# A change to a kernel

A Trainium2 kernel in Tile. Each change is traced through the code before it is run; then its result is given, and at the end why.

## The inputs

The reference program's inputs, by name, type and shape:

~~~text
L0_attn_a_x: float32 [4, 1024, 256]
L0_attn_a_kernel: float32 [3, 16, 256, 64]
L0_attn_a_WO: float32 [1, 1024, 256]
L0_attn_b_w_down_q: float32 [128, 256]
L0_attn_b_w_down_kv: float32 [128, 256]
L0_attn_b_w_up_q: float32 [1024, 128]
L0_attn_b_w_up_k: float32 [1024, 128]
L0_attn_b_w_up_v: float32 [1024, 128]
L0_attn_b_w_out: float32 [256, 1024]
L0_attn_b_ln_scale: float32 [256]
L0_attn_b_ln_bias: float32 [256]
L0_ffn_w1: float32 [256, 1024]
L0_ffn_b1: float32 [1024]
L0_ffn_w2: float32 [1024, 256]
L0_ffn_b2: float32 [256]
~~~

## The kernel

This version passes the check below.

~~~python
from contextlib import ExitStack
import concourse.bass as bass
import concourse.tile as tile
from concourse import mybir
from concourse.bass import ts
from concourse.masks import make_identity
from concourse._compat import with_exitstack
F32 = mybir.dt.float32
AF = mybir.ActivationFunctionType
ALU = mybir.AluOpType
AX = mybir.AxisListType
PSUM = bass.MemoryType.PSUM
P = 128
B, S, D = 4, 1024, 256
H, DH = 16, 64
F = 1024
NC = D // P
NT = S // P
NF = F // P
QB = 512
NQB = S // QB
TQ = QB // P
SQ = 32
NG = P // SQ
HB = 2
NHB = NT // HB
LAG = 4
NK = 2 * NT + 1
SENT = NG * HB * NK * SQ
POOL_DMA = 5
EPS = 1e-5
@with_exitstack
def hybrid_block_kernel(
    ctx: ExitStack,
    tc: tile.TileContext,
    x, wqkv_a, wo_a, wdq, wdkv, wuq, wuk, wuv, wo_b, ln_s, ln_b, w1, b1, w2, b2,
    rope_cos, rope_sin, out,
):
    nc = tc.nc
    ctx.enter_context(tc.manual_schedule())
    const = ctx.enter_context(tc.tile_pool(name="const", bufs=1))
    small = ctx.enter_context(tc.tile_pool(name="small", bufs=6))
    ps_sc = ctx.enter_context(tc.tile_pool(name="ps_sc", bufs=3, space=PSUM))
    ps_mm = ctx.enter_context(tc.tile_pool(name="ps_mm", bufs=2, space=PSUM))
    pool = lambda name, bufs: ctx.enter_context(tc.tile_pool(name=name, bufs=bufs))
    pp, tp, ptp, otp, tmp = pool("p", 2), pool("T", 2), pool("pT", 2), pool("oT", 1), pool("tmp", 1)
    lowp, highp, xnp, rp = pool("low", 2), pool("high", 2), pool("xn", 1), pool("rope", 2)
    qkp, vp, wp, wop = pool("qk", 2), pool("v", 2), pool("wp", 2), pool("wo", 2)
    xv = x.rearrange("(b t p) d -> b p t d", p=P, t=NT)
    ov = out.rearrange("(b t p) d -> b p t d", p=P, t=NT)
    xs = [const.tile([P, NT, D], F32, tag=f"x{b}", name=f"x{b}") for b in range(B)]
    for h in range(NQB):
        nc.sync.dma_start(xs[0][:, ts(h, TQ), :], xv[0, :, ts(h, TQ), :])
    ident = const.tile([P, P], F32, name="ident")
    make_identity(nc, ident)
    eps = const.tile([P, 1], F32, name="eps")
    nc.vector.memset(eps, EPS)
    b1_sb = const.tile([P, NF], F32, name="b1_sb")
    lns_sb = const.tile([P, NC], F32, name="lns_sb")
    lnb_sb = const.tile([P, NC], F32, name="lnb_sb")
    w1_sb = const.tile([P, NC, F], F32, name="w1_sb")
    w2_sb = const.tile([P, NF, D], F32, name="w2_sb")
    b2_sb = const.tile([P, D], F32, name="b2_sb")
    wd_sb = const.tile([P, 2, NC, P], F32, name="wd_sb")
    cos_sb = const.tile([P, S], F32, name="cos_sb")
    sin_sb = const.tile([P, S], F32, name="sin_sb")
    def load_rest():
        for b in range(1, B):
            nc.sync.dma_start(xs[b], xv[b])
        nc.gpsimd.dma_start(w1_sb, w1.rearrange("(c p) f -> p c f", p=P))
        nc.gpsimd.dma_start(w2_sb, w2.rearrange("(c p) d -> p c d", p=P))
        nc.gpsimd.dma_start(b2_sb, b2.partition_broadcast(P))
        for i, w in enumerate((wdq, wdkv)):
            nc.gpsimd.dma_start(wd_sb[:, i], w.rearrange("(c p) r -> p c r", p=P))
        for j in range(2):
            nc.gpsimd.dma_start(cos_sb[j * DH : (j + 1) * DH, :], rope_cos)
            nc.gpsimd.dma_start(sin_sb[j * DH : (j + 1) * DH, :], rope_sin)
        nc.gpsimd.dma_start(b1_sb, b1.rearrange("(c p) -> p c", p=P))
        nc.gpsimd.dma_start(lns_sb, ln_s.rearrange("(c p) -> p c", p=P))
        nc.gpsimd.dma_start(lnb_sb, ln_b.rearrange("(c p) -> p c", p=P))
    def scaling(name, blocks, again=False):
        where = {}
        for b, qb in blocks:
            for t in range(TQ):
                where[b, qb * TQ + t] = len(where)
        m = len(where)
        mv = const.tile([P, m, 2], F32, name=f"{name}_mv")
        rstd = const.tile([P, m], F32, name=f"{name}_rstd")
        shift = const.tile([P, m], F32, name=f"{name}_shift")
        more = const.tile([P, m], F32, name=f"{name}_more") if again else None
        def measure(b, t):
            stats = small.tile([P, 6], F32, tag="stats", name="stats")
            nc.vector.bn_stats(stats, xs[b][:, t, :])
            nc.vector.bn_aggr(mv[:, where[b, t], :], stats)
        def finish():
            nc.scalar.activation(rstd, mv[:, :, 1], AF.Sqrt, bias=eps)
            nc.vector.reciprocal(rstd, rstd)
            if again:
                nc.vector.tensor_mul(more, mv[:, :, 1], rstd)
                nc.vector.tensor_mul(more, more, rstd)
                nc.scalar.activation(more, more, AF.Sqrt, bias=eps)
                nc.vector.reciprocal(more, more)
            nc.vector.tensor_mul(shift, mv[:, :, 0], rstd)
            nc.vector.tensor_scalar_mul(shift, shift, -1.0)
        def get(b, t):
            i = slice(where[b, t], where[b, t] + 1)
            return shift[:, i], rstd[:, i], more[:, i] if again else None
        return measure, finish, {k: (lambda k=k: get(*k)) for k in where}
    def standardize(dst, src, shift, rstd):
        nc.scalar.activation(dst, src, AF.Identity, scale=rstd, bias=shift)
    def transposed(dst, src, c, affine=None):
        tr = ps_mm.tile([P, TQ, P], F32, tag="mm", name="tr")
        for t in range(TQ):
            nc.tensor.transpose(tr[:, t, :], src[:, t, ts(c, P)], ident)
        trf = tr.rearrange("p t q -> p (t q)")
        if affine is None:
            nc.scalar.copy(dst[:, c, :], trf)
        else:
            nc.scalar.activation(
                dst[:, c, :], trf, AF.Identity,
                scale=affine[0][:, c : c + 1], bias=affine[1][:, c : c + 1],
            )
    def paired(out, parts, first=True, last=True):
        for i, (lhsT, rhs) in enumerate(parts):
            for j in range(2):
                nc.tensor.matmul(
                    out[ts(j, DH)], lhsT[:, ts(j, DH)], rhs[j],
                    start=(first and i == 0), stop=(last and i == len(parts) - 1),
                )
    def attention(prep_batch, prep_pair, wo):
        pairs = [(b, pr) for b in range(B) for pr in range(NF)]
        steps = [(g, qs) for g in range(len(pairs)) for qs in range(NT)]
        n = len(steps)
        pieces, first = {}, []
        tiles, wos = {}, {}
        def load_out(g):
            wos[g] = wop.tile([P, D], F32, tag="wo", name="wo")
            nc.gpsimd.dma_start(wos[g], wo[ts(pairs[g][1], P), :])
        for g, (b, pr) in enumerate(pairs):
            for k, f in prep_batch(b) if pr == 0 else ():
                first.append(f) if g == 0 else pieces.setdefault(NT * g - 4 * NT + k, []).append(f)
            tiles[g], load, work = prep_pair(b, pr)
            if g < 2:
                first.insert(g, load)
            else:
                pieces.setdefault(NT * g - NT - 4, []).append(load)
            pieces.setdefault(NT * g - 1, []).append(lambda g=g: load_out(g))
            for k, f in work:
                first.append(f) if g == 0 else pieces.setdefault(NT * g - NT + k, []).append(f)
        av = {}
        sc, probs, total, T, pT, oT = {}, {}, {}, {}, {}, {}
        def scores(s):
            g, qs = steps[s]
            qT, kT = tiles[g]["qT"], tiles[g]["kT"]
            for j in range(2):
                sc[s, j] = ps_sc.tile([P, S], F32, tag="sc", name="sc")
            for m in range(S // 512):
                for j in range(2):
                    rows = slice(j * DH, (j + 1) * DH)
                    nc.tensor.matmul(
                        sc[s, j][:, ts(m, 512)], qT()[rows, ts(qs, P)], kT()[rows, ts(m, 512)],
                        start=True, stop=True,
                    )
        def exponentials(s, j):
            if j == 0:
                probs[s] = pp.tile([P, NK, NG, SQ], F32, tag="p", name="p")
                total[s] = small.tile([P, 2], F32, tag="total", name="total")
            nmax = small.tile([P, 1], F32, tag="nmax", name="nmax")
            nc.vector.tensor_reduce(nmax, sc[s, j], AX.X, ALU.max, negate=True)
            nc.scalar.activation(
                probs[s][:, ts(j, NT)].rearrange("p k c i -> p (k c i)"), sc.pop((s, j)), AF.Exp,
                bias=nmax, accum_out=total[s][:, j : j + 1],
            )
        def invert(s):
            t = total.pop(s)
            nc.vector.reciprocal(t, t)
            nc.scalar.copy(
                probs[s][:, 2 * NT].rearrange("p (j c) i -> p j (c i)", j=2),
                t.unsqueeze(2).to_broadcast([P, 2, DH]),
            )
        def turn(s):
            h, q = divmod(s, HB)
            if q == 0:
                T[h] = tp.tile([P, SENT], F32, tag="T", name="T").rearrange(
                    "p (c q k i) -> p c q k i", c=NG, q=HB, k=NK
                )
            nc.vector.transpose(
                T[h][:, :, q, :, :].rearrange("p c k i -> p k c i"), probs.pop(s)
            )
        squares = [(a, c) for a in range(NG) for c in range(NG)]
        def send(h, engine, which):
            if h not in pT:
                pT[h] = ptp.tile([P, SENT], F32, tag="pT", name="pT").rearrange(
                    "p (a q k i) -> p a q k i", a=NG, q=HB, k=NK
                )
            for a, c in which:
                engine.dma_start(pT[h][ts(c, SQ), a], T[h][ts(a, SQ), c])
        def weigh(h, part):
            v = tiles[HB * h // NT]["v"]()
            if part == 0:
                av[h] = ps_mm.tile([P, HB * P], F32, tag="mm", name="av")
            half = range(part * NT // 2, (part + 1) * NT // 2)
            paired(
                av[h], [(v[:, k], [pT[h][:, :, :, j * NT + k, :] for j in range(2)]) for k in half],
                first=(part == 0), last=(part == 1),
            )
            if part == 1:
                got = tmp.tile([P, HB * P], F32, tag="sums", name="sums")
                nc.scalar.copy(got, av.pop(h))
                oT[h] = otp.tile([P, HB * P], F32, tag="oT", name="oT")
                nc.gpsimd.tensor_tensor(
                    oT[h].rearrange("p (q a i) -> p a q i", a=NG, i=SQ),
                    got.rearrange("p (a q i) -> p a q i", a=NG, i=SQ),
                    pT.pop(h)[:, :, :, 2 * NT, :],
                    op=ALU.mult,
                )
        def project(h):
            g, t0 = divmod(HB * h, NT)
            b, pr = pairs[g]
            po = ps_mm.tile([P, HB, D], F32, tag="mm", name="po")
            for t in range(HB):
                paired(po[:, t, :], [(oT[h][:, ts(t, P)], [wos[g]] * 2)])
            oT.pop(h)
            got = tmp.tile([P, HB, D], F32, tag="tmp", name="got")
            nc.scalar.copy(got, po)
            xd = xs[b][:, t0 : t0 + HB, :]
            nc.gpsimd.tensor_add(xd, xd, got)
        def steps_with(others):
            for k, f in others:
                pieces.setdefault(k, []).append(f)
            for s in range(-1, n + LAG + 1):
                h, part = divmod(s - LAG, HB)
                ahead = 0 <= s + 1 < n
                if 0 <= s < n:
                    invert(s)
                if ahead:
                    scores(s + 1)
                    exponentials(s + 1, 0)
                if part == 0 and 0 <= s // HB - 1 < n // HB:
                    send(s // HB - 1, nc.gpsimd, squares[len(squares) - POOL_DMA :])
                    T.pop(s // HB - 1)
                if part == 0 and 0 <= h - 1 < n // HB:
                    project(h - 1)
                if 0 <= h < n // HB:
                    weigh(h, part)
                if ahead:
                    exponentials(s + 1, 1)
                if 0 <= s < n:
                    turn(s)
                if part == 1 and 0 <= s < n:
                    send(s // HB, nc.sync, squares[: len(squares) - POOL_DMA])
                for f in pieces.get(s, ()):
                    f()
        return first, steps_with
    blocks = [(b, qb) for b in range(B) for qb in range(NQB)]
    class Rows:
        def __init__(self, name, sets, again=False):
            self.finish, self.get, self.by = [], {}, {}
            for i, which in enumerate(sets):
                measure, finish, get = scaling(f"{name}{i}", which, again)
                self.finish.append(finish)
                self.get.update(get)
                self.by.update({k: measure for k in get})
        def measure(self, n, t):
            b, t = blocks[n][0], blocks[n][1] * TQ + t
            self.by[b, t](b, t)
        def factors(self, n, t):
            return self.get[blocks[n][0], blocks[n][1] * TQ + t]()
    def ffn(rows, store):
        xn, hT, gT, po = {}, {}, {}, {}
        def normed(n):
            b, qb = blocks[n]
            xn[n] = xnp.tile([P, TQ, D], F32, tag="xn", name="xn")
            for t in range(TQ):
                xt = xs[b][:, qb * TQ + t, :]
                standardize(xn[n][:, t, :], xt, *rows.factors(n, t)[:2])
                nc.gpsimd.tensor_add(xt, xt, b2_sb)
        def turned(n):
            hT[n] = lowp.tile([P, NC, QB], F32, tag="low", name="hT")
            for c in range(NC):
                transposed(hT[n], xn[n], c)
        def up(n, f):
            if f == 0:
                gT[n] = tp.tile([P, SENT], F32, tag="T", name="gT")[
                    :, : NF * QB
                ].rearrange("p (f q) -> p f q", f=NF)
            ph = ps_sc.tile([P, QB], F32, tag="sc", name="ph")
            for c in range(NC):
                nc.tensor.matmul(
                    ph, w1_sb[:, c, ts(f, P)], hT[n][:, c, :],
                    start=(c == 0), stop=(c == NC - 1),
                )
            nc.scalar.activation(gT[n][:, f, :], ph, AF.Gelu, bias=b1_sb[:, f : f + 1])
        def down(n, t):
            b, qb = blocks[n]
            if t % 2 == 0:
                po[n] = ps_mm.tile([P, 2, D], F32, tag="mm", name="po")
            for f in range(NF):
                nc.tensor.matmul(
                    po[n][:, t % 2, :], gT[n][:, f, ts(t, P)], w2_sb[:, f, :],
                    start=(f == 0), stop=(f == NF - 1),
                )
            if t % 2:
                t0 = qb * TQ + t - 1
                xd = xs[b][:, t0 : t0 + 2, :]
                nc.vector.tensor_add(xd, xd, po[n])
                if store:
                    nc.sync.dma_start(ov[b, :, t0 : t0 + 2, :], xd)
        return normed, turned, up, down
    def ffn_between(rows, store, n_steps, nxt=None, prologue=(), ramp=None):
        normed, turned, up, down = ffn(rows, store)
        prologue = list(prologue)
        n = n_steps
        ends = [(n - 20 + i, lambda i=i: rows.measure(i // TQ, i % TQ)) for i in range(2 * TQ)]
        ends += [(n - 2, lambda: rows.finish[0]()), (n - 2, lambda: normed(0)), (n - 1, lambda: turned(0))]
        ends += [(n - 1 + (0, 0, 0, 1, 2, 2, 3, 3)[f], lambda f=f: up(0, f)) for f in range(NF)]
        ends += [(n, lambda: normed(1))]
        ends += [(n + 1, lambda m=m, t=t: rows.measure(m, t)) for m in range(2, 6) for t in range(TQ)]
        ends += [(n + 2, lambda: rows.finish[1]()), (n + 3, lambda: turned(1)), (n + 4, lambda: down(0, 0))]
        def rest():
            for t in range(1, TQ):
                down(0, t)
            for m in range(1, len(blocks)):
                for f in range(NF):
                    up(m, f)
                    if f == 1 and m + 1 < len(blocks):
                        normed(m + 1)
                    if f == 2 and m == 1:
                        for i in range(2 * TQ):
                            rows.measure(6 + i // TQ, i % TQ)
                    if f == 3 and nxt:
                        for t in range(TQ):
                            nxt.measure(m - 1, t) if m <= 6 else None
                    if f == 4 and m == 3:
                        rows.finish[2]()
                        if nxt:
                            nxt.finish[0]()
                    for _ in range((0, 0, 0, 0, 1, 1, 2, 2)[m]):
                        if prologue:
                            prologue.pop(0)()
                if m + 1 < len(blocks):
                    turned(m + 1)
                    for t in range(TQ):
                        down(m, t)
            while prologue:
                prologue.pop(0)()
            if nxt:
                nxt.finish[1]()
            else:
                for t in range(TQ):
                    down(len(blocks) - 1, t)
        last = [(t - 1, lambda t=t: down(len(blocks) - 1, t)) for t in range(TQ)]
        if nxt:
            last += [
                (12 + 2 * i, lambda i=i: nxt.measure(6 + i // TQ, i % TQ)) for i in range(2 * TQ)
            ] + [(30, lambda: nxt.finish[2]())]
        return ends, rest, last
    def layer_a():
        scale_a = 1.0 / (DH * DH * H)
        hTs = {}
        rows = Rows("a", (blocks[:1], blocks[1:2], blocks[2:]))
        def batch_a(b):
            work = []
            for qb in range(NQB):
                k = {}
                def straight(t, b=b, k=k, qb=qb):
                    if t == 0 and b == 0:
                        for i in range(TQ):
                            rows.measure(qb, i)
                        rows.finish[qb]()
                    if t == 0:
                        k["xn"] = xnp.tile([P, TQ, D], F32, tag="xn", name="xn")
                    standardize(
                        k["xn"][:, t, :], xs[b][:, qb * TQ + t, :],
                        *rows.factors(NQB * b + qb, t)[:2],
                    )
                def turned(c, b=b, k=k, qb=qb):
                    if c == 0:
                        p, tag = ((lowp, "low"), (highp, "high"))[qb]
                        hTs[b, qb] = p.tile([P, NC, QB], F32, tag=tag, name="hT")
                    transposed(hTs[b, qb], k["xn"], c)
                work += [(10 * qb + t, lambda t=t, f=straight: f(t)) for t in range(TQ)]
                work += [(10 * qb + 5 + 2 * c, lambda c=c, f=turned: f(c)) for c in range(NC)]
            return work
        def pair_a(b, pr):
            made = {}
            def load():
                w = made["w"] = wp.tile([P, 3, NC, P], F32, tag="w", name="w")
                for i in (1, 0, 2):
                    nc.gpsimd.dma_start(
                        w[:, i], wqkv_a[i, :, ts(pr, P)].rearrange("(c p) f -> p c f", p=P)
                    )
            def qk(i, qb):
                name = ("qT", "kT")[i]
                if qb == 0:
                    made[name] = qkp.tile([P, S], F32, tag=name, name=name)
                pq = ps_mm.tile([P, QB], F32, tag="mm", name="pq")
                paired(pq, [
                    (made["w"][:, i, c, :], [hTs[b, qb][:, c, :]] * 2) for c in range(NC)
                ])
                dst = made[name][:, ts(qb, QB)]
                if i == 0:
                    nc.scalar.mul(dst, pq, scale_a)
                else:
                    nc.scalar.copy(dst, pq)
            def values(m):
                if m == 0:
                    made["v"] = vp.tile([P, NT, P], F32, tag="v", name="v")
                pv = ps_mm.tile([P, 2, P], F32, tag="mm", name="pv")
                for t in range(2):
                    qb, tt = divmod(2 * m + t, TQ)
                    paired(pv[:, t, :], [
                        (hTs[b, qb][:, c, ts(tt, P)], [made["w"][:, 2, c, :]] * 2)
                        for c in range(NC)
                    ])
                nc.scalar.copy(made["v"][:, ts(m, 2), :], pv)
            work = [(5 - 4 * i + 2 * qb, lambda i=i, qb=qb: qk(i, qb)) for i in (1, 0) for qb in range(NQB)]
            work += [(5 + 2 * m, lambda m=m: values(m)) for m in range(NT // 2)]
            return {name: lambda name=name: made[name] for name in ("qT", "kT", "v")}, load, work
        later = [(4 + i, lambda i=i: rows.measure(2 + i // TQ, i % TQ)) for i in range(6 * TQ)]
        later += [(4 + 6 * TQ, lambda: rows.finish[2]())]
        first, steps = attention(batch_a, pair_a, wo_a)
        return first, lambda others: steps(later + others)
    def layer_b(rows):
        scale_b = 1.0 / 8.0
        cs = {}
        def batch_b(b):
            work = []
            for qb in range(NQB):
                k = {}
                def first(t, b=b, k=k, qb=qb):
                    if t == 0:
                        if b:
                            k["x1"] = xnp.tile([P, TQ, D], F32, tag="xn", name="x1")
                        else:
                            k["x1"] = ptp.tile([P, SENT], F32, tag="pT", name="x1")[
                                :, : TQ * D
                            ].rearrange("p (t d) -> p t d", t=TQ)
                    xt = xs[b][:, qb * TQ + t, :]
                    standardize(k["x1"][:, t, :], xt, *rows.factors(NQB * b + qb, t)[:2])
                    nc.gpsimd.tensor_add(xt, xt, k["x1"][:, t, :])
                def second(t, b=b, k=k, qb=qb):
                    x1 = k["x1"][:, t, :]
                    nc.scalar.mul(x1, x1, rows.factors(NQB * b + qb, t)[2])
                def turned(c, k=k):
                    if c == 0:
                        k["hT"] = lowp.tile([P, NC, QB], F32, tag="low", name="hT")
                    transposed(k["hT"], k["x1"], c, affine=(lns_sb, lnb_sb))
                def down(i, k=k, qb=qb):
                    if qb == 0:
                        cs[b, i] = highp.tile([P, NC, QB], F32, tag="high", name=f"c{i}").rearrange(
                            "p c q -> p (c q)"
                        )
                    pc = ps_mm.tile([P, QB], F32, tag="mm", name="pc")
                    paired(pc, [(wd_sb[:, i, c, :], [k["hT"][:, c, :]] * 2) for c in range(NC)])
                    nc.scalar.copy(cs[b, i][:, ts(qb, QB)], pc)
                work += [(10 * qb + t, lambda t=t, f=first: f(t)) for t in range(TQ)]
                work += [(10 * qb + t + 2, lambda t=t, f=second: f(t)) for t in range(TQ)]
                work += [(10 * qb + 7 + 2 * c, lambda c=c, f=turned: f(c)) for c in range(NC)]
                work += [(3 * NT + 1 - 2 * i, lambda i=i, f=down: f(i)) for i in range(2)]
            return work
        def pair_b(b, pr):
            made = {}
            def load():
                w = made["w"] = wp.tile([P, 3, NC, P], F32, tag="w", name="w")[:, :, 0, :]
                for i, up in enumerate((wuq, wuk, wuv)):
                    nc.gpsimd.dma_start(w[:, i], up[:, ts(pr, P)])
            def qk(i, qb):
                pq = ps_mm.tile([P, QB], F32, tag="mm", name="pq")
                paired(pq, [(made["w"][:, i, :], [cs[b, i][:, ts(qb, QB)]] * 2)])
                straight = rp.tile([P, QB], F32, tag="straight", name="straight")
                made[i, qb] = straight
                nc.scalar.mul(straight, pq, (scale_b, 1.0)[i])
            def rotate(i, qb):
                name, cols = ("qT", "kT")[i], ts(qb, QB)
                if qb == 0:
                    made[name] = qkp.tile([P, S], F32, tag=name, name=name)
                straight, dst = made[i, qb], made[name][:, cols]
                nc.gpsimd.tensor_mul(dst, straight, cos_sb[:, cols])
                nc.gpsimd.tensor_mul(straight, straight, sin_sb[:, cols])
                for r in range(2):
                    nc.gpsimd.dma_start(dst[r::2], straight[1 - r :: 2], accum_op=ALU.add)
            def values(qb):
                if qb == 0:
                    made["v"] = vp.tile([P, NT, P], F32, tag="v", name="v")
                pv = ps_mm.tile([P, TQ, P], F32, tag="mm", name="pv")
                for t in range(TQ):
                    lhsT = cs[b, 1][:, ts(qb * TQ + t, P)]
                    paired(pv[:, t, :], [(lhsT, [made["w"][:, 2, :]] * 2)])
                nc.scalar.copy(made["v"][:, ts(qb, TQ), :], pv)
            work = []
            for i in (1, 0):
                for qb in range(NQB):
                    k = 3 - 4 * i + 2 * qb
                    work += [(k, lambda i=i, qb=qb: qk(i, qb))]
                    work += [(k + 1, lambda i=i, qb=qb: rotate(i, qb))]
            work += [(5 + 2 * qb, lambda qb=qb: values(qb)) for qb in range(NQB)]
            return {name: lambda name=name: made[name] for name in ("qT", "kT", "v")}, load, work
        return attention(batch_b, pair_b, wo_b)
    n_steps = B * NF * NT
    sets = (blocks[:2], blocks[2:6], blocks[6:])
    first_a, steps_a = layer_a()
    rows_b = Rows("b", sets, again=True)
    first_b, steps_b = layer_b(rows_b)
    end_a, rest_a, ramp_b = ffn_between(Rows("f", sets), False, n_steps, rows_b, first_b)
    end_b, rest_b, _ = ffn_between(Rows("g", sets), True, n_steps)
    for f in first_a[:2]:
        f()
    load_rest()
    for f in first_a[2:]:
        f()
    steps_a(end_a)
    rest_a()
    steps_b(ramp_b + end_b)
    rest_b()
def _rope_tables():
    import numpy as np
    base = 10000.0
    inv_freq = 1.0 / base ** (np.arange(0, DH, 2, dtype=np.float32) / DH)
    freqs = np.outer(np.arange(S, dtype=np.float32), inv_freq)
    cos = np.concatenate([np.cos(freqs), np.cos(freqs)], -1)[:, ::2]
    sin = np.concatenate([np.sin(freqs), np.sin(freqs)], -1)[:, ::2]
    cos = np.repeat(cos.T, 2, axis=0)
    sin = np.repeat(sin.T, 2, axis=0)
    sin[1::2] *= -1.0
    return cos.astype(np.float32), sin.astype(np.float32)
def kernel(**inputs):
    import numpy as np
    import concourse.bacc as bacc
    from concourse.bass_utils import run_bass_kernel_spmd
    given = {k: np.asarray(v) for k, v in inputs.items()}
    a, b, f = "L0_attn_a_", "L0_attn_b_", "L0_ffn_"
    cos, sin = _rope_tables()
    laid = {
        "x": given[a + "x"].reshape(B * S, D),
        "wqkv_a": given[a + "kernel"].transpose(0, 2, 1, 3).reshape(3, D, F),
        "wo_a": given[a + "WO"][0].reshape(DH, H, D).transpose(1, 0, 2).reshape(F, D),
        "wdq": given[b + "w_down_q"].T,
        "wdkv": given[b + "w_down_kv"].T,
        "wuq": given[b + "w_up_q"].T,
        "wuk": given[b + "w_up_k"].T,
        "wuv": given[b + "w_up_v"].T,
        "wo_b": given[b + "w_out"].T,
        "ln_s": given[b + "ln_scale"],
        "ln_b": given[b + "ln_bias"],
        "w1": given[f + "w1"],
        "b1": given[f + "b1"],
        "w2": given[f + "w2"],
        "b2": given[f + "b2"],
        "rope_cos": cos,
        "rope_sin": sin,
    }
    nc = bacc.Bacc("TRN2", target_bir_lowering=False, num_devices=1)
    arrays, args = {}, []
    for name, v in laid.items():
        arrays[f"in_{name}"] = v = np.ascontiguousarray(v)
        args.append(
            nc.dram_tensor(f"in_{name}", v.shape, mybir.dt.from_np(v.dtype), kind="ExternalInput").ap()
        )
    args.append(nc.dram_tensor("out_0", (B * S, D), F32, kind="ExternalOutput").ap())
    with tile.TileContext(nc) as tc:
        hybrid_block_kernel(tc, *args)
    r = run_bass_kernel_spmd(nc, [arrays], core_ids=[0])
    return r.results[0]["out_0"].reshape(B, S, D)
~~~

## The check

Each version is built for the chip and then run in the instruction-level simulator with its race detector on. The run must end, and the outputs must be finite and agree with the reference within bounds. A version can fail by a data race, a semaphore race, a deadlock, NaN or inf, wrong values, a read of memory that it has not written, or a refusal by the build. The simulator fills memory that was never written with NaN and refuses most reads of bytes that still belong to an earlier tile. Tile gives a tile its slot at its first write; tiles of one tag take their slots in the order in which the code first writes them, while other ready work may be reordered; a deadlock over slots is found when the kernel is built.

## Change 1, to the kernel above

~~~diff
--- before.py
+++ after.py
@@ -187,7 +187,10 @@
             nc.vector.transpose(
                 T[h][:, :, q, :, :].rearrange("p c k i -> p k c i"), probs.pop(s)
             )
-        squares = [(a, c) for a in range(NG) for c in range(NG)]
+        squares = [
+            ((a + 2 * i) % NG, (c + 2 * (i ^ x)) % NG)
+            for x in range(2) for a in range(2) for c in range(2) for i in range(2)
+        ]
         def send(h, engine, which):
             if h not in pT:
                 pT[h] = ptp.tile([P, SENT], F32, tag="pT", name="pT").rearrange(
@@ -462,38 +465,43 @@
         def pair_b(b, pr):
             made = {}
             def load():
-                w = made["w"] = wp.tile([P, 3, NC, P], F32, tag="w", name="w")[:, :, 0, :]
+                made["w"] = wp.tile([P, 3, NC, P], F32, tag="w", name="w")
                 for i, up in enumerate((wuq, wuk, wuv)):
-                    nc.gpsimd.dma_start(w[:, i], up[:, ts(pr, P)])
-            def qk(i, qb):
+                    nc.gpsimd.dma_start(made["w"][:, i, 0, :], up[:, ts(pr, P)])
+            def change_over():
+                w = made["w"][:, :2].rearrange("p i c (f r) -> p i c f r", r=2)
+                for r in range(2):
+                    nc.gpsimd.tensor_copy(w[:, :, 1, :, r], w[:, :, 0, :, 1 - r])
+            def qk(i, qb, turned):
                 pq = ps_mm.tile([P, QB], F32, tag="mm", name="pq")
-                paired(pq, [(made["w"][:, i, :], [cs[b, i][:, ts(qb, QB)]] * 2)])
-                straight = rp.tile([P, QB], F32, tag="straight", name="straight")
-                made[i, qb] = straight
-                nc.scalar.mul(straight, pq, (scale_b, 1.0)[i])
+                paired(pq, [(made["w"][:, i, turned, :], [cs[b, i][:, ts(qb, QB)]] * 2)])
+                name = ("qT", "kT")[i]
+                if turned:
+                    dst = made[i, qb] = rp.tile([P, QB], F32, tag="turned", name="turned")
+                else:
+                    if qb == 0:
+                        made[name] = qkp.tile([P, S], F32, tag=name, name=name)
+                    dst = made[name][:, ts(qb, QB)]
+                nc.scalar.mul(dst, pq, (scale_b, 1.0)[i])
             def rotate(i, qb):
-                name, cols = ("qT", "kT")[i], ts(qb, QB)
-                if qb == 0:
-                    made[name] = qkp.tile([P, S], F32, tag=name, name=name)
-                straight, dst = made[i, qb], made[name][:, cols]
-                nc.gpsimd.tensor_mul(dst, straight, cos_sb[:, cols])
-                nc.gpsimd.tensor_mul(straight, straight, sin_sb[:, cols])
-                for r in range(2):
-                    nc.gpsimd.dma_start(dst[r::2], straight[1 - r :: 2], accum_op=ALU.add)
+                dst, turned = made[("qT", "kT")[i]][:, ts(qb, QB)], made[i, qb]
+                nc.gpsimd.tensor_mul(dst, dst, cos_sb[:, ts(qb, QB)])
+                nc.gpsimd.tensor_mul(turned, turned, sin_sb[:, ts(qb, QB)])
+                nc.gpsimd.tensor_add(dst, dst, turned)
             def values(qb):
                 if qb == 0:
                     made["v"] = vp.tile([P, NT, P], F32, tag="v", name="v")
                 pv = ps_mm.tile([P, TQ, P], F32, tag="mm", name="pv")
                 for t in range(TQ):
                     lhsT = cs[b, 1][:, ts(qb * TQ + t, P)]
-                    paired(pv[:, t, :], [(lhsT, [made["w"][:, 2, :]] * 2)])
+                    paired(pv[:, t, :], [(lhsT, [made["w"][:, 2, 0, :]] * 2)])
                 nc.scalar.copy(made["v"][:, ts(qb, TQ), :], pv)
-            work = []
+            work = [(-2, change_over)]
             for i in (1, 0):
                 for qb in range(NQB):
                     k = 3 - 4 * i + 2 * qb
-                    work += [(k, lambda i=i, qb=qb: qk(i, qb))]
-                    work += [(k + 1, lambda i=i, qb=qb: rotate(i, qb))]
+                    work += [(k + m, lambda i=i, qb=qb, m=m: qk(i, qb, m)) for m in range(2)]
+                    work += [(k + 2, lambda i=i, qb=qb: rotate(i, qb))]
             work += [(5 + 2 * qb, lambda qb=qb: values(qb)) for qb in range(NQB)]
             return {name: lambda name=name: made[name] for name in ("qT", "kT", "v")}, load, work
         return attention(batch_b, pair_b, wo_b)
@@ -522,7 +530,7 @@
     sin = np.concatenate([np.sin(freqs), np.sin(freqs)], -1)[:, ::2]
     cos = np.repeat(cos.T, 2, axis=0)
     sin = np.repeat(sin.T, 2, axis=0)
-    sin[1::2] *= -1.0
+    sin[0::2] *= -1.0
     return cos.astype(np.float32), sin.astype(np.float32)
 def kernel(**inputs):
     import numpy as np
~~~

### Trace

1. The hunks, in order.
 - `squares`: same name, new order of (a, c); the calls of `send` slice it at `len(squares) - POOL_DMA` for the sync and gpsimd queues. It touches `T[h]` and `pT[h]`.
 - `load` of `pair_b`: `made["w"]` is now the whole `[P, 3, NC, P]` tile (tag "w", 2 slots), with DMAs writing only `[:, i, 0, :]`.
 - `change_over`: new; gpsimd copies from plane 0 to plane 1 of `w[:, :2]`.
 - `qk(i, qb, turned)`: reads plane `turned`; writes `qT`/`kT` or the rope tile "turned" (2 slots).
 - `rotate`: three gpsimd elementwise ops replace two multiplies and two accumulating DMAs.
 - `values`: reads `[:, 2, 0, :]`.
 - `work`: `(-2, change_over)`, `(k + m, qk)`, `(k + 2, rotate)`.
 - `sin[0::2] *= -1.0` replaces `sin[1::2]`.

2. Does the new `squares` still hold each of the 16 blocks once? Row is a+2i and column is c+2(i^x), with all four variables in {0,1}. For x=0, a=0, c=0 it gives (0,0),(2,2); for x=1 it gives (0,2),(2,0); the last four, with x=1 and a=1, are (1,2),(3,0),(1,3),(3,1). Row fixes a and i, column fixes c and i^x, so the map is one to one. The split is 11 on sync and 5 on gpsimd. Both parts write disjoint `pT[h][ts(c, SQ), a]` blocks, so the full tile is written.

3. Does the rotation keep its sign? Before, `dst[0::2]` received `straight[1::2]` times the odd sin row (-sin), and `dst[1::2]` received `straight[0::2]` times the even row (+sin). Now plane 1 swaps adjacent weight columns, so the turned product has row 0 equal to the old row 1, multiplied by `sin[0::2]`, which is now -sin. Row 1 is the old row 0 times +sin. Both rows of a pair hold the same angle from `np.repeat(…, 2, axis=0)`. The algebra agrees, and the scale is applied to both planes by the same `nc.scalar.mul`.

4. Are the new operands legal? `change_over` reads and writes SBUF on gpsimd over views `[P, 2, 64]`, with partitions from dim 0 and an element step of 2. `rotate` is SBUF only: `dst`, `turned`, `cos_sb`, `sin_sb`. The Trainium skill, in "GPSIMD Engine Reference", forbids that engine only PSUM, and none is used here. The same page warns that consecutive Pool instructions are no barrier between Q7 cores, but these operands keep each partition on itself, and Tile supplies the semaphores.

5. Does the later `rotate` fall after a score that needs it? Pieces for g≥1 run at `NT * g - NT + k`, after the `scores(s + 1)` of the same trip. For i=0, qb=1, k=5, so `rotate` is at 8g-8+7 = 8g-1, while `scores(8g)` is emitted earlier in that same trip. That score reads `qT()[rows, ts(0, P)]`, columns 0 to 127, in the qb=0 half, rotated at 8g-3. The qb=1 columns of qT are first read at qs=4, emitted at s=8g+3. For i=1 the rotates are at 8g-7 and 8g-5, before any score of g. This closes.

6. Do slots turn over? "turned" is written at k+1 and consumed at k+2; the next one is written at k+3, so two slots suffice. For "w", `load` of g is at 8g-12, and the last reader of g-2 (`values(1)`, k=7) is at 8(g-2)-8+7 = 8g-17. For qT, the first write is at 8g-5; the last score of g-2 is emitted at s=8g-10. No cycle appears.

7. Does `change_over` run before the turned `qk` for every pair? For g=0 the order of `first` is load 0, load 1, the batch work, then pair work in list order, beginning with `change_over`, then `qk`. All of it passes through `prologue`, whose closing `while prologue` drains what is left. Pair 0 closes.

 For a middle pair, g=16: load at 116, `change_over` at 118, first plain `qk` at 119, turned at 120. This closes. For g=31: load at 236, `change_over` at 238, `qk` turned at 240.

 For g=2: load at 4, `change_over` at 6, turned `qk` at 8. This closes too.

8. That leaves g=1. Its load is in `first` by `first.insert(g, load)`. Its work goes through `pieces.setdefault(NT * g - NT + k, [])`, so `change_over` has key 8-8-2 = -2. The only consumer is `for f in pieces.get(s, ()):` inside `for s in range(-1, n + LAG + 1):`. The first s is -1. Is key -2 consumed anywhere else? `steps_with` only adds `others` to `pieces`; `first` receives works only `if g == 0`; `prologue` is built from `first_b`. Nothing else reads `pieces`. In the earlier code the smallest k was 3-4 = -1, giving key -1, which is run. The new entry is one below the range and is silently dropped.

9. What then reads plane 1 of that tile? For g=1, i=1, qb=0: m=0 at key -1 reads `made["w"][:, 1, 0, :]`, loaded. m=1 at key 0 reads `made["w"][:, 1, 1, :]` in the trip s=0. The tile of pair 1 has had only `[:, i, 0, :]` written by its three DMAs. The only other writer of plane 1 is the dropped `change_over`. With two "w" slots, layer A's loads filled all of `w[:, i]`, both planes, so plane 1 of this slot holds an earlier tile's bytes. The matmul reads bytes that this tile has never written.

10. Could a fault come earlier or rank higher? Layer A does not use `pair_b`, and its only change is the `squares` order, closed in step 2. Layer B's pair 0 closed in step 7. The builder's plan is not visibly broken: the tile has a first write from its load, and the extra accesses are ordered within the tile.

11. Forecast: the first trouble is in layer B, pair 1, where the turned key matmul reads plane 1 of a weight tile whose swap was filed under key -2 and never run. This is fixed by the loop bounds and holds on every schedule. Since those bytes belong to an earlier tile, the simulator should refuse the read before any wrong number could reach the output.

Verdict before the run: it reads memory that it has not written, or goes out of bounds (chance of passing: 3 in 100).

### Result

The version read memory that it had not written, or went out of bounds.

~~~text
RuntimeError: Attempt to read data for sbuf tensor w_13700 (id: 1993) accessed memory that's potentially conflicting with
  - w_12184 (line 391, id: 1797)
~~~

## Trying a fix

Steps 8 and 9 found this fault: key -2 drops pair 1's `change_over`. The refused tensor `w_13700` (id 1993) is likely that pair's weight tile. The conflicting `w_12184` (line 391, id 1797) is likely an earlier `pair_a` tile of tag "w".

~~~diff
--- before.py
+++ after.py
@@ -497,5 +497,5 @@
                     paired(pv[:, t, :], [(lhsT, [made["w"][:, 2, 0, :]] * 2)])
                 nc.scalar.copy(made["v"][:, ts(qb, TQ), :], pv)
-            work = [(-2, change_over)]
+            work = [(-1, change_over)]
             for i in (1, 0):
                 for qb in range(NQB):
~~~

Key `8 * 1 - 8 - 1` is -1, the first trip. The swap stands first in `work`, so it precedes both key products. Later pairs load at 8g-12 and swap at 8g-9, before the turned product at 8g-8. Pair 0 keeps its list order. No tile or space is added, and the slot order stays. The remaining risk is a race or wrong rotation in layer B that the refusal hid; the signs and the column swap agree on recount. Chance of passing: 91 in 100.

The patched version passed the check.

The pass confirms that filing the swap at key -1 cures the fault; the patched version was not run on a chip. The order follows from the list: the swap precedes both key products in pair 1. For pairs from g=2 on, it gives up the one trip between the swap and the first plain product. Starting the loop at -2 looks like another place to mend, but was not run.

## Why change 1 failed

A work list run by key loses any entry whose key lies below the loop's start; the bounds of `range(-1, n + LAG + 1)` decide that. Before the change the smallest k was 3 - 4 = -1, and layer B read plane 0 only.

The rule on foreign bytes comes from the check. By the code, a chip would be harmed: pair 1 would rotate with stale weights (not run).

The trace in hindsight. The forecast was right. Step 8 decided it: key -2 against a loop that starts at -1, with nothing else reading `pieces`; step 9 named the reader.

The keys of the failing version recount: g=2 gives 4, 6 and 8; g=16 gives 116, 118, 119 and 120; g=31 gives 236, 238 and 240. In the patched version the swaps move one trip later, to 7, 119 and 239, still ahead of the turned products.

One side remark is too wide. Step 4 says the GPSIMD page "forbids that engine only PSUM"; that page also keeps DMA transpose off GpSimd and reports 64-bit integer adds rejected. Neither occurs here.

The failing run settles that the failure is met at a "w" tile. The pass of the patched version supports the closings on the new `squares`, the sign of `sin` and the slots in steps 2, 3 and 6, in the simulator only.

To carry over. When a change adds work at an earlier offset to a table of pieces keyed by step, compute the smallest key for the first group filed there and compare it with the start of the loop that runs the table. A key below that start is dropped without any error.
